# A change to a kernel

A Trainium2 kernel in Tile for eight cores. Each change is traced through the code before it is run; then its result is given, and at the end why.

## The inputs

From the reference program:

~~~python
kernel_name = 'mk_audio_tower_d1_tok_audfeat1024_r4_1b0c00'
~~~

The reference program's inputs, by name, type and shape, before any split over the cores:

~~~text
x: bfloat16 [16, 375, 256]
L0_tok_W: bfloat16 [256, 768]
L0_tok_b: bfloat16 [256]
L0_attn_Wi: bfloat16 [768, 256]
L0_attn_conv_w: bfloat16 [384, 1, 4]
L0_attn_conv_b: bfloat16 [384]
L0_attn_Wg: bfloat16 [768, 384]
L0_attn_bg: bfloat16 [768]
L0_attn_forget_base: bfloat16 [384]
L0_attn_Wo: bfloat16 [256, 384]
L0_ffn_w1: bfloat16 [1024, 256]
L0_ffn_b1: bfloat16 [1024]
L0_ffn_w2: bfloat16 [256, 1024]
L0_ffn_b2: bfloat16 [256]
~~~

## The kernel

This version passes the check below.

~~~python
from concourse import mybir, bass
from concourse.masks import make_identity
from concourse.replica_groups import get_cc_xor_peer_info
A = mybir.ActivationFunctionType
O = mybir.AluOpType
BF = mybir.dt.bfloat16
F = mybir.dt.float32
U16 = mybir.dt.uint16
ET = mybir.EngineType
NT = 369
TP = 123
def input_shard_spec():
    return {"x": (("core_a", "core_b", "hbm"), None, None)}
def kernel(tc, ins, outs):
    nc = tc.nc
    act, dve, pool, pe, sp = nc.scalar, nc.vector, nc.gpsimd, nc.tensor, nc.sync
    x = ins["x"][:, :, :].rearrange("b t f -> (b t) f")
    out_view = outs[0][:, :, :].rearrange("(r b) (j p) f -> b j p r f", r=8, p=TP)
    with (
        tc.tile_pool(name="p", bufs=1) as p,
        tc.tile_pool(name="w", bufs=4) as wk,
        tc.tile_pool(name="ps", bufs=1, space=bass.MemoryType.PSUM) as ps_pool,
        tc.manual_schedule(),
    ):
        warm = p.tile([128, 256], BF, name="warm")
        dve.memset(warm[:], 0.0)
        ident = p.tile([128, 128], BF, name="ident")
        make_identity(nc, ident[:])
        xT = [p.tile([128, 2, 384], BF, name=f"xT{b}") for b in range(2)]
        xoff = [0, 9]
        WT = p.tile([128, 6, 256], BF, name="WT")
        WiT = p.tile([128, 2, 768], BF, name="WiT")
        WgT = p.tile([128, 3, 768], BF, name="WgT")
        WoT = p.tile([128, 3, 256], BF, name="WoT")
        w1T = p.tile([128, 2, 1024], BF, name="w1T")
        w2T = p.tile([128, 8, 256], BF, name="w2T")
        sp.dma_start_transpose(xT[0][:], x[0:384, :])
        sp.dma_start_transpose(WT[:], ins["L0_tok_W"][:, :])
        rows = p.tile([20, 128], BF, name="rows")
        sp.dma_start(out=rows[14:20, :], in_=ins["L0_attn_bg"][:].rearrange("(c p) -> c p", p=128))
        sp.dma_start_transpose(xT[1][:], x[366:750, :])
        sp.dma_start_transpose(WiT[:], ins["L0_attn_Wi"][:, :])
        sp.dma_start_transpose(WgT[:], ins["L0_attn_Wg"][:, :])
        cw = p.tile([128, 3, 4], BF, name="cw")
        act.dma_start(out=cw[:], in_=ins["L0_attn_conv_w"][:, :, :].rearrange("(c p) o k -> p c (o k)", p=128))
        act.dma_start(out=rows[3:6, :], in_=ins["L0_attn_forget_base"][:].rearrange("(c p) -> c p", p=128))
        act.dma_start(out=rows[0:3, :], in_=ins["L0_attn_conv_b"][:].rearrange("(c p) -> c p", p=128))
        act.dma_start(out=rows[6:14, :], in_=ins["L0_ffn_b1"][:].rearrange("(c p) -> c p", p=128))
        tokb = p.tile([128, 256], BF, name="tokb")
        pool.memset(tokb[:], 0.0)
        act.dma_start(out=tokb[0:1], in_=ins["L0_tok_b"][:].unsqueeze(0))
        act.preload_act_table_set("natural_log_exp_and_others")
        bgr = p.tile([128, 768], BF, name="bgr")
        pool.memset(bgr[:], 0.0)
        b2bc = p.tile([128, 256], BF, name="b2bc")
        sp.dma_start(out=bgr[0:1], in_=ins["L0_attn_bg"][:].unsqueeze(0))
        sp.dma_start_transpose(w1T[:], ins["L0_ffn_w1"][:, :])
        sp.dma_start_transpose(w2T[:], ins["L0_ffn_w2"][:, :])
        sp.dma_start_transpose(WoT[:], ins["L0_attn_Wo"][:, :])
        sp.dma_start(out=b2bc[:], in_=ins["L0_ffn_b2"][:].partition_broadcast(128))
        ones = p.tile([128, NT], BF, name="ones")
        dve.memset(ones[:], 1.0)
        mhalf = p.tile([128, 1], F, name="mhalf")
        dve.memset(mhalf[:], -0.5)
        c1 = p.tile([128, 1], F, name="c1")
        dve.memset(c1[:], 1.0 + 1e-6)
        one = p.tile([128, 1], F, name="one")
        dve.memset(one[:], 1.0)
        o256 = p.tile([128, 128], BF, name="o256")
        dve.memset(o256[:], 1.0 / 256)
        o1024 = p.tile([128, 128], BF, name="o1024")
        dve.memset(o1024[:], 1.0 / 1024)
        gu = [p.tile([128, 3, 372], BF, name=f"gu{b}") for b in range(2)]
        for b in range(2):
            pool.memset(gu[b][:, :, 0:3], 0.0)
        h1 = [p.tile([TP, 3, 256], BF, name=f"h1_{b}") for b in range(2)]
        h2 = [p.tile([TP, 3, 256], BF, name=f"h2_{b}") for b in range(2)]
        hb = [p.tile([TP, 3, 256], F, name=f"hb_{b}") for b in range(2)]
        mine = [p.tile([TP, 3, 256], BF, name=f"mine_{b}") for b in range(2)]
        every = [[p.tile([TP, 8, 256], BF, name=f"every_{b}{j}") for j in range(3)] for b in range(2)]
        hn1T = [p.tile([128, 2, NT], BF, name=f"hn1T_{b}") for b in range(2)]
        hn2T = [p.tile([128, 2, NT], BF, name=f"hn2T_{b}") for b in range(2)]
        gg = [p.tile([128, 3, NT], BF, name=f"gg_{b}") for b in range(2)]
        uu = [p.tile([128, 3, NT], BF, name=f"uu_{b}") for b in range(2)]
        th = [p.tile([128, 3, NT], F, name=f"th_{b}") for b in range(2)]
        si = [p.tile([128, 3, NT], BF, name=f"si_{b}") for b in range(2)]
        al = [p.tile([128, 3, NT], F, name=f"al_{b}") for b in range(2)]
        a2 = [p.tile([128, 3, NT], F, name=f"a2_{b}") for b in range(2)]
        be = [p.tile([128, 3, NT], BF, name=f"be_{b}") for b in range(2)]
        xt = [p.tile([128, 3, NT], BF, name=f"xt_{b}") for b in range(2)]
        hs = [p.tile([128, 3, NT], BF, name=f"hs_{b}") for b in range(2)]
        y = [p.tile([128, 3, NT], BF, name=f"y_{b}") for b in range(2)]
        g1 = [p.tile([128, 8, NT], BF, name=f"g1_{b}") for b in range(2)]
        w1s = p.tile([128, 2, 1024], BF, name="w1s")
        w1a = p.tile([128, 2, 1024], BF, name="w1a")
        w2s = p.tile([128, 8, 256], BF, name="w2s")
        w2a = p.tile([128, 8, 256], BF, name="w2a")
        al1 = p.tile([128, 2, 512], BF, name="al1")
        al2 = p.tile([128, 256], BF, name="al2")
        cwf = p.tile([128, 3, 4], F, name="cwf")
        diag = p.tile([128, 12, 128], BF, name="diag")
        cols = p.tile([128, 20], F, name="cols")
        convb, fb, b1c = cols[:, 0:3], cols[:, 3:6], cols[:, 6:14]
        bgh = p.tile([128, 6], F, name="bgh")
        nabs = p.tile([128, 3], F, name="nabs")
        sps = p.tile([128, 3], F, name="sps")
        spl = p.tile([128, 3], F, name="spl")
        kk = p.tile([128, 3], F, name="kk")
        psum = ps_pool.tile([128, 8, 512], F, name="psum")
        ring = {"banks": [4, 5, 6, 7], "n": 0}
        def tm():
            bank = ring["banks"][ring["n"] % len(ring["banks"])]
            ring["n"] += 1
            return psum[:, bank]
        def set_ring(*banks):
            ring["banks"], ring["n"] = banks, 0
        class LN:
            def __init__(self, dst, res):
                self.dst = dst
                self.res = res
                self.h = tm()[0:TP, 0:256]
            def copy(self):
                act.copy(out=self.res, in_=self.h)
            def st1(self):
                self.st = wk.tile([TP, 6], F, name="st")
                dve.bn_stats(out=self.st[:], in_=self.h)
            def st2(self):
                self.mv = wk.tile([TP, 2], F, name="mv")
                dve.bn_aggr(out=self.mv[:], in_=self.st[:])
            def st3(self):
                self.rs = wk.tile([TP, 1], F, name="rs")
                dve.tensor_scalar(out=self.rs[:], in0=self.mv[:, 1:2], scalar1=1e-5, scalar2=None, op0=O.add)
                pool.tensor_tensor(out=self.rs[:], in0=self.rs[:], in1=mhalf[0:TP], op=O.pow)
            def stats(self):
                self.st1()
                self.st2()
                self.st3()
            def norm(self, src=None):
                self.hn = wk.tile([TP, 256], BF, name="hn")
                dve.tensor_scalar(out=self.hn[:], in0=self.res if src is None else src, scalar1=self.mv[:, 0:1], scalar2=self.rs[:], op0=O.subtract, op1=O.mult)
            def transpose(self):
                self.pt = tm().bitcast(BF)[:, 0:248].rearrange("p (k t) -> p k t", k=2)[:, :, 0:TP]
                for k in range(2):
                    pe.transpose(self.pt[:, k], self.hn[:, 128 * k:128 * (k + 1)], ident[0:TP, 0:TP])
            def evac(self, eng=None):
                if eng is act:
                    act.copy(out=self.dst, in_=self.pt)
                else:
                    dve.tensor_copy(out=self.dst, in_=self.pt)
        def stats2(ta, tb):
            ta.st1()
            tb.st1()
            ta.st2()
            tb.st2()
            ta.st3()
            tb.st3()
        def tok(b, j):
            t = LN(hn1T[b][:, :, TP * j:TP * (j + 1)], h1[b][:, j])
            for o in range(3):
                for k in range(2):
                    s = xoff[b] + 3 * o + TP * j
                    pe.matmul(t.h, xT[b][:, k, s:s + TP], WT[:, 2 * o + k, :], start=(o == 0 and k == 0), stop=False)
            pe.matmul(t.h, ones[:, 0:TP], tokb[:], start=False, stop=True)
            return t
        def warmup(n):
            pw = tm()
            for _ in range(n):
                pe.matmul(pw[:, 0:256], warm[:, 0:128], warm[:], start=True, stop=True)
        def fm(bank, *parts):
            for i, mm in enumerate(parts):
                for n, (l, r) in enumerate(mm):
                    pe.matmul(psum[:, bank + i, 0:NT], l, r, start=(n == 0), stop=(n == len(mm) - 1))
            return psum[:, bank:bank + len(parts), 0:NT]
        def mm_wi(b, c):
            return [(WiT[:, k, 128 * c:128 * (c + 1)], hn1T[b][:, k]) for k in range(2)]
        def mm_conv(b, c):
            return [(diag[:, 4 * c + k], gu[b][:, c, k:k + NT]) for k in range(4)]
        def mm_wg(b, c):
            bias = [] if b == 0 else [(bgr[:, 128 * c:128 * (c + 1)], ones[:])]
            return bias + [(WgT[:, k, 128 * c:128 * (c + 1)], uu[b][:, k]) for k in range(3)]
        def uu_evac(b, c, ps):
            dve.tensor_scalar(out=uu[b][:, c], in0=ps, scalar1=convb[:, c:c + 1], scalar2=None, op0=O.add)
        def uu_evac_act(b, c, ps):
            act.activation(out=uu[b][:, c], in_=ps, func=A.Identity, bias=convb[:, c:c + 1])
        def tanh(b, c, ps, bias=None):
            dst = th[b][:, c] if c < 3 else si[b][:, c - 3]
            if bias is None:
                act.activation(out=dst, in_=ps, func=A.Tanh, scale=0.5)
            else:
                act.activation(out=dst, in_=ps, func=A.Tanh, scale=0.5, bias=bias)
        def tanh2(b, c, ps):
            dst = th[b][:, c:c + 2] if c < 3 else si[b][:, c - 3:c - 1]
            act.activation(out=dst, in_=ps, func=A.Tanh, scale=0.5)
        def gated_u(b, eng, c0, c1_):
            eng.tensor_scalar(out=si[b][:, c0:c1_], in0=si[b][:, c0:c1_], scalar1=1.0, scalar2=None, op0=O.add)
            eng.tensor_tensor(out=si[b][:, c0:c1_], in0=si[b][:, c0:c1_], in1=uu[b][:, c0:c1_], op=O.mult)
        def alpha(b, c):
            act.activation(out=al[b][:, c], in_=th[b][:, c], func=A.Exp, scale=kk[:, c:c + 1], bias=kk[:, c:c + 1])
        def alpha2(b, c, eng=pool):
            eng.tensor_tensor(out=a2[b][:, c], in0=al[b][:, c], in1=al[b][:, c], op=O.mult)
        def beta(b, c0, c1_):
            act.activation(out=be[b][:, c0:c1_], in_=a2[b][:, c0:c1_], func=A.Sqrt, scale=-1.0, bias=c1[:])
        def make_xt(b, c0, c1_):
            dve.tensor_tensor(out=xt[b][:, c0:c1_], in0=be[b][:, c0:c1_], in1=si[b][:, c0:c1_], op=O.mult)
        def scan(b, c):
            dve.tensor_tensor_scan(out=hs[b][:, c], data0=al[b][:, c], data1=xt[b][:, c], initial=0.0, op0=O.mult, op1=O.add)
        def gate(b, c, eng=dve):
            eng.tensor_tensor(out=y[b][:, c], in0=gg[b][:, c], in1=hs[b][:, c], op=O.mult)
        def wo(b, j, t=None, cs=range(3)):
            if t is None:
                t = LN(hn2T[b][:, :, TP * j:TP * (j + 1)], h2[b][:, j])
                pe.matmul(t.h, ident[0:TP, 0:TP], h1[b][:, j], start=True, stop=False)
            for c in cs:
                pe.matmul(t.h, y[b][:, c, TP * j:TP * (j + 1)], WoT[:, c, :], start=False, stop=(c == 2))
            return t
        def ffn1(b, t0_, t1_, cs=range(8), banks=(0, 1, 2, 3)):
            n = t1_ - t0_
            for c in cs:
                ps = psum[:, banks[c % len(banks)], 0:n]
                for k in range(2):
                    pe.matmul(ps, w1s[:, k, 128 * c:128 * (c + 1)], hn2T[b][:, k, t0_:t1_], start=(k == 0), stop=(k == 1))
                act.activation(out=g1[b][:, c, t0_:t1_], in_=ps, func=A.Gelu, bias=b1c[:, c:c + 1])
        def add_b2(b, j):
            pool.tensor_tensor(out=hb[b][:, j], in0=h2[b][:, j], in1=b2bc[0:TP], op=O.add)
        def ffn2(b, j, ps, cs=range(8)):
            ps = ps[0:TP, 0:256]
            for c in cs:
                pe.matmul(ps, g1[b][:, c, TP * j:TP * (j + 1)], w2s[:, c], start=(c == 0), stop=(c == 7))
            if 7 in cs:
                return finish(b, j, ps)
        def ffn2_pair(b, j, bank, cs):
            for c in cs:
                for i in range(2):
                    pe.matmul(bank[0:TP, 256 * i:256 * i + 256], g1[b][:, c, TP * (j + i):TP * (j + i + 1)], w2s[:, c], start=(c == 0 and i == 0), stop=(c == 7 and i == 1))
            if 7 in cs:
                return [finish(b, j + i, bank[0:TP, 256 * i:256 * i + 256]) for i in range(2)]
        def finish(b, j, ps):
            return dve.tensor_tensor(out=mine[b][:, j], in0=ps, in1=hb[b][:, j], op=O.add)
        def sign1(dst, src):
            dve.tensor_scalar(out=dst, in0=src, scalar1=-(2.0 ** -126), scalar2=2.0 ** -126, op0=O.max, op1=O.min)
        def sign2(dst):
            dve.tensor_scalar(out=dst, in0=dst, scalar1=2.0 ** 126, scalar2=None, op0=O.mult)
        def magnitude(dst, src):
            dve.tensor_scalar(out=dst.bitcast(U16), in0=src.bitcast(U16), scalar1=0x7FFF, scalar2=None, op0=O.bitwise_and)
        warmup(18)
        dve.tensor_copy(out=cwf[:], in_=cw[:])
        for n in range(12):
            dve.tensor_scalar(out=diag[:, n], in0=ident[:], scalar1=cwf[:, n // 4, n % 4:n % 4 + 1], scalar2=None, op0=O.mult)
        t0 = [tok(0, 0)]
        pcol = psum[:, 0].bitcast(BF)[:, 0:20]
        pe.transpose(pcol, rows[:], ident[0:20, 0:20])
        dve.tensor_copy(out=cols[:], in_=pcol)
        dve.scalar_tensor_tensor(out=nabs[:], in0=fb, scalar=-1.0, in1=fb, op0=O.mult, op1=O.min)
        act.activation(out=sps[:], in_=nabs[:], func=A.Exp)
        act.activation(out=spl[:], in_=sps[:], func=A.Ln, bias=one[:])
        t0 += [tok(0, 1), tok(0, 2)]
        t0[0].stats()
        t0[0].copy()
        t0[1].stats()
        t0[1].copy()
        t0[2].st1()
        t0[2].copy()
        act.preload_act_table_set("gelu_and_others")
        t0[0].norm()
        t0[2].st2()
        t0[1].norm()
        t0[2].st3()
        t1 = [tok(1, 0)]
        t0[0].transpose()
        t0[0].evac()
        t1[0].st1()
        t1[0].copy()
        t1.append(tok(1, 1))
        t0[1].transpose()
        t0[1].evac()
        t0[2].norm()
        t1[0].st2()
        t0[2].transpose()
        t1.append(tok(1, 2))
        t1[1].st1()
        t1[1].copy()
        t0[2].evac()
        t1[0].st3()
        t1[1].st2()
        t1[2].st1()
        t1[2].copy()
        t1[1].st3()
        dve.scalar_tensor_tensor(out=kk[:], in0=fb, scalar=0.0, in1=spl[:], op0=O.max, op1=O.add)
        ps_a = fm(0, mm_wi(0, 3), mm_wi(0, 4))
        t1[2].st2()
        dve.tensor_copy(out=gu[0][:, 0, 3:372], in_=ps_a[:, 0])
        act.copy(out=gu[0][:, 1, 3:372], in_=ps_a[:, 1])
        t1[2].st3()
        t1[0].norm()
        t1[1].norm()
        ps_b = fm(2, mm_wi(0, 5), mm_wi(0, 0))
        act.copy(out=gu[0][:, 2, 3:372], in_=ps_b[:, 0])
        act.activation(out=gg[0][:, 0], in_=ps_b[:, 1], func=A.Gelu)
        ps_c = fm(0, mm_wi(0, 1), mm_wi(0, 2))
        act.activation(out=gg[0][:, 1:3], in_=ps_c, func=A.Gelu)
        set_ring(6, 7, 5)
        t1[2].norm()
        dve.tensor_scalar(out=kk[:], in0=kk[:], scalar1=-4.0, scalar2=None, op0=O.mult)
        dve.tensor_scalar(out=bgh[:], in0=cols[:, 14:20], scalar1=0.5, scalar2=None, op0=O.mult)
        for j in range(3):
            t1[j].transpose()
            t1[j].evac()
        ps_a = fm(2, mm_conv(0, 0), mm_conv(0, 1))
        uu_evac(0, 0, ps_a[:, 0])
        uu_evac_act(0, 1, ps_a[:, 1])
        act.preload_act_table_set("exp_and_others")
        ps_b = fm(4, mm_conv(0, 2))
        uu_evac(0, 2, ps_b[:, 0])
        ps_a = fm(0, mm_wi(1, 3), mm_wi(1, 4))
        ps_b = fm(6, mm_wi(1, 5))
        act.copy(out=gu[1][:, 0, 3:372], in_=ps_a[:, 0])
        dve.tensor_copy(out=gu[1][:, 1, 3:372], in_=ps_a[:, 1])
        dve.tensor_copy(out=gu[1][:, 2, 3:372], in_=ps_b[:, 0])
        magnitude(w1a[:], w1T[:])
        sign1(w1s[:], w1T[:])
        ps_a = fm(2, mm_wg(0, 0), mm_wg(0, 1))
        ps_b = fm(5, mm_wg(0, 2))
        ps_c = fm(0, mm_conv(1, 0))
        tanh(0, 0, ps_a[:, 0], bgh[:, 0:1])
        tanh(0, 1, ps_a[:, 1], bgh[:, 1:2])
        alpha(0, 0)
        alpha2(0, 0)
        tanh(0, 2, ps_b[:, 0], bgh[:, 2:3])
        alpha(0, 1)
        alpha2(0, 1)
        alpha(0, 2)
        alpha2(0, 2)
        magnitude(w2a[:], w2T[:])
        sign2(w1s[:])
        uu_evac(1, 0, ps_c[:, 0])
        ps_a = fm(6, mm_wg(0, 3), mm_wg(0, 4))
        tanh(0, 3, ps_a[:, 0], bgh[:, 3:4])
        tanh(0, 4, ps_a[:, 1], bgh[:, 4:5])
        ps_a = fm(4, mm_wg(0, 5))
        tanh(0, 5, ps_a[:, 0], bgh[:, 5:6])
        act.preload_act_table_set("sqrt_and_others")
        ps_c = fm(1, mm_conv(1, 1))
        sign1(w2s[:], w2T[:])
        dve.tensor_scalar(out=WoT[:], in0=WoT[:], scalar1=0.5, scalar2=None, op0=O.mult)
        uu_evac(1, 1, ps_c[:, 0])
        beta(0, 0, 1)
        beta(0, 1, 3)
        act.preload_act_table_set("exp_and_others")
        ps_c = fm(0, mm_conv(1, 2))
        gated_u(0, dve, 0, 3)
        uu_evac(1, 2, ps_c[:, 0])
        pa = [psum[:, 2], psum[:, 3]]
        for i in range(2):
            for k in range(2):
                pe.matmul(pa[i], o256[:], w1a[:, k, 512 * i:512 * (i + 1)], start=(k == 0), stop=(k == 1))
        ps_a = fm(0, mm_wg(1, 0), mm_wg(1, 1))
        ps_b = fm(7, mm_wg(1, 2))
        ps_c = fm(5, mm_wg(1, 3), mm_wg(1, 4))
        ps_d = fm(4, mm_wg(1, 5))
        tanh2(1, 0, ps_a)
        tanh(1, 2, ps_b[:, 0])
        for c in range(3):
            alpha(1, c)
        tanh2(1, 3, ps_c)
        tanh(1, 5, ps_d[:, 0])
        act.preload_act_table_set("sqrt_and_others")
        def scale_w1(k, i):
            pool.tensor_tensor(out=w1s[:, k, 512 * i:512 * (i + 1)], in0=w1s[:, k, 512 * i:512 * (i + 1)], in1=al1[:, i], op=O.mult)
        def scale_w2(q):
            pool.tensor_tensor(out=w2s[:, 2 * q:2 * q + 2], in0=w2s[:, 2 * q:2 * q + 2], in1=al2[:].unsqueeze(1).to_broadcast([128, 2, 256]), op=O.mult)
        dve.tensor_copy(out=al1[:, 0], in_=pa[0])
        scale_w1(0, 0)
        scale_w1(1, 0)
        make_xt(0, 0, 1)
        sign2(w2s[:])
        scan(0, 0)
        make_xt(0, 1, 3)
        gate(0, 0)
        scan(0, 1)
        gate(0, 1)
        scan(0, 2)
        alpha2(1, 0)
        alpha2(1, 1)
        dve.tensor_copy(out=al1[:, 1], in_=pa[1])
        gate(0, 2)
        set_ring(2, 3, 0)
        t0 = [wo(0, j, None, range(2)) for j in range(3)]
        for j in range(3):
            wo(0, j, t0[j], [2])
        alpha2(1, 2, dve)
        t0[0].st1()
        t0[1].st1()
        t0[0].st2()
        t0[2].st1()
        t0[0].st3()
        t0[1].st2()
        t0[2].st2()
        t0[1].st3()
        t0[2].st3()
        scale_w1(0, 1)
        scale_w1(1, 1)
        pal2 = psum[:, 1]
        for k in range(8):
            pe.matmul(pal2[:, 0:256], o1024[:], w2a[:, k], start=(k == 0), stop=(k == 7))
        gated_u(1, dve, 0, 3)
        dve.tensor_copy(out=al2[:], in_=pal2[:, 0:256])
        ps_a = fm(7, mm_wi(1, 0))
        ps_b = fm(5, mm_wi(1, 1), mm_wi(1, 2))
        set_ring(4, 1)
        t0[0].norm(t0[0].h)
        beta(1, 0, 1)
        beta(1, 1, 3)
        act.preload_act_table_set("gelu_and_others")
        act.activation(out=gg[1][:, 0], in_=ps_a[:, 0], func=A.Gelu)
        act.activation(out=gg[1][:, 1:3], in_=ps_b, func=A.Gelu)
        warmup(4)
        set_ring(4, 1)
        t0[0].transpose()
        t0[1].norm(t0[1].h)
        make_xt(1, 0, 1)
        t0[1].transpose()
        t0[2].norm(t0[2].h)
        scan(1, 0)
        t0[0].evac()
        t0[2].transpose()
        make_xt(1, 1, 3)
        t0[1].evac()
        t0[2].evac()
        scan(1, 1)
        for q in range(4):
            scale_w2(q)
        gate(1, 0)
        scan(1, 2)
        gate(1, 1)
        gate(1, 2)
        last = []
        fb0 = (1, 4, 7)
        ffn1(0, 0, NT, range(0, 4), fb0)
        for j in range(3):
            t0[j].copy()
        set_ring(2, 3, 0)
        t1 = [wo(1, j, None, range(2)) for j in range(3)]
        for j in range(3):
            wo(1, j, t1[j], [2])
        t1[0].st1()
        t1[0].copy()
        t1[1].st1()
        t1[0].st2()
        t1[2].st1()
        t1[0].st3()
        ffn1(0, 0, NT, [4], fb0)
        t1[1].copy()
        t1[2].copy()
        t1[1].st2()
        t1[2].st2()
        t1[1].st3()
        t1[2].st3()
        for c in range(5, 8):
            ffn1(0, 0, NT, [c], fb0)
            for k in range(2 * (c - 5), 2 * (c - 5) + 2):
                ffn2_pair(0, 0, psum[:, 6], [k])
                ffn2(0, 2, psum[:, 5], [k])
        for j in range(3):
            add_b2(0, j)
        t1[0].norm()
        t1[1].norm()
        set_ring(2, 3, 0)
        t1[0].transpose()
        t1[0].evac()
        t1[2].norm()
        t1[1].transpose()
        t1[1].evac()
        last += ffn2_pair(0, 0, psum[:, 6], [6, 7])
        t1[2].transpose()
        t1[2].evac()
        last.append(ffn2(0, 2, psum[:, 5], [6, 7]))
        for j in range(3):
            add_b2(1, j)
        fb1 = (7, 1, 4)
        T2 = 2 * TP
        ffn1(1, 0, T2, range(0, 4), fb1)
        for c in range(4, 8):
            ffn1(1, 0, T2, [c], fb1)
            ffn2(1, 0, psum[:, 2], [c - 4])
            ffn2(1, 1, psum[:, 3], [c - 4])
        for c in range(0, 4):
            ffn1(1, T2, NT, [c], fb1)
            ffn2(1, 0, psum[:, 2], [c + 4])
        ffn1(1, T2, NT, range(4, 6), fb1)
        ffn2(1, 1, psum[:, 3], range(4, 8))
        ffn1(1, T2, NT, range(6, 8), fb1)
        ffn2(1, 2, psum[:, 0])
        with tc.collective(replica_groups=[list(range(8))], shared_outs=[e[:] for ev in every for e in ev], sems=6) as cc:
            tc.add_manual_dep(
                cc.barrier_signals[0], last[0].ins.name,
                mybir.DependencyInfo(mybir.DependencyClass.Sync, mybir.DependencyReason.DATA),
                reason="ready once the weights' transposes are done")
            pieces = [[(0, 0)], [(0, 1)], [(0, 2)], [(1, 0)], [(1, 1)], [(1, 2)]]
            for arm in tc.SwitchCoreId([ET.Pool, ET.SP], n=512):
                r = arm.logical % 8
                if r == 0:
                    cc.wait_entry_barrier(synchronizes=[every[0][0][:]])
                    n = sum(get_cc_xor_peer_info(arm.logical ^ q, q, node_id_4=arm.node_id_4).peer_dma_mask.bit_count() for q in range(1, 8))
                    for i, piece in enumerate(pieces):
                        for b, j in piece:
                            sp.dma_start(out=out_view[b, j][:, 0:1], in_=mine[b][:, j].unsqueeze(1))
                        cc.wait_inc(cc.sems[i], n * len(piece), acquire=[every[b][j][:] for b, j in piece])
                        for b, j in piece:
                            sp.dma_start(out=out_view[b, j][:, 1:8], in_=every[b][j][:, 1:8])
                else:
                    pi = get_cc_xor_peer_info(arm.logical, r, node_id_4=arm.node_id_4)
                    for i, piece in enumerate(pieces):
                        for b, j in piece:
                            cc.remote_dma(every[b][j][:, r], mine[b][:, j], remote_sem=cc.sems[i], pid=pi.peer_pid, routing_id=pi.peer_routing_id, dma_engine_mask=pi.peer_dma_mask)
~~~

## The check

Each version is built for the chip and then run in the instruction-level simulator with its race detector on. The run must end, and the outputs must be finite and agree with the reference within bounds. A version can fail by a data race, a semaphore race, a deadlock, NaN or inf, wrong values, a read of memory that it has not written, or a refusal by the build. The simulator fills memory that was never written with NaN and refuses most reads of bytes that still belong to an earlier tile. Tile gives a tile its slot at its first write; tiles of one tag take their slots in the order in which the code first writes them, while other ready work may be reordered; a deadlock over slots is found when the kernel is built.

## Change 1, to the kernel above

~~~diff
--- before.py
+++ after.py
@@ -162,8 +162,8 @@
                     pe.matmul(t.h, xT[b][:, k, s:s + TP], WT[:, 2 * o + k, :], start=(o == 0 and k == 0), stop=False)
             pe.matmul(t.h, ones[:, 0:TP], tokb[:], start=False, stop=True)
             return t
-        def warmup(n):
-            pw = tm()
+        def warmup(n, bank=None):
+            pw = tm() if bank is None else psum[:, bank]
             for _ in range(n):
                 pe.matmul(pw[:, 0:256], warm[:, 0:128], warm[:], start=True, stop=True)
         def fm(bank, *parts):
@@ -191,9 +191,10 @@
         def tanh2(b, c, ps):
             dst = th[b][:, c:c + 2] if c < 3 else si[b][:, c - 3:c - 1]
             act.activation(out=dst, in_=ps, func=A.Tanh, scale=0.5)
-        def gated_u(b, eng, c0, c1_):
-            eng.tensor_scalar(out=si[b][:, c0:c1_], in0=si[b][:, c0:c1_], scalar1=1.0, scalar2=None, op0=O.add)
-            eng.tensor_tensor(out=si[b][:, c0:c1_], in0=si[b][:, c0:c1_], in1=uu[b][:, c0:c1_], op=O.mult)
+        def gated_u1(b):
+            dve.tensor_scalar(out=si[b][:], in0=si[b][:], scalar1=1.0, scalar2=None, op0=O.add)
+        def gated_u2(b):
+            dve.tensor_tensor(out=si[b][:], in0=si[b][:], in1=uu[b][:], op=O.mult)
         def alpha(b, c):
             act.activation(out=al[b][:, c], in_=th[b][:, c], func=A.Exp, scale=kk[:, c:c + 1], bias=kk[:, c:c + 1])
         def alpha2(b, c, eng=pool):
@@ -242,6 +243,10 @@
             dve.tensor_scalar(out=dst, in0=dst, scalar1=2.0 ** 126, scalar2=None, op0=O.mult)
         def magnitude(dst, src):
             dve.tensor_scalar(out=dst.bitcast(U16), in0=src.bitcast(U16), scalar1=0x7FFF, scalar2=None, op0=O.bitwise_and)
+        def scale_w1(k, i):
+            pool.tensor_tensor(out=w1s[:, k, 512 * i:512 * (i + 1)], in0=w1s[:, k, 512 * i:512 * (i + 1)], in1=al1[:, i], op=O.mult)
+        def scale_w2(q):
+            pool.tensor_tensor(out=w2s[:, 2 * q:2 * q + 2], in0=w2s[:, 2 * q:2 * q + 2], in1=al2[:].unsqueeze(1).to_broadcast([128, 2, 256]), op=O.mult)
         warmup(18)
         dve.tensor_copy(out=cwf[:], in_=cw[:])
         for n in range(12):
@@ -316,6 +321,7 @@
         act.copy(out=gu[1][:, 0, 3:372], in_=ps_a[:, 0])
         dve.tensor_copy(out=gu[1][:, 1, 3:372], in_=ps_a[:, 1])
         dve.tensor_copy(out=gu[1][:, 2, 3:372], in_=ps_b[:, 0])
+        pool.tensor_scalar(out=WoT[:], in0=WoT[:], scalar1=0.5, scalar2=None, op0=O.mult)
         magnitude(w1a[:], w1T[:])
         sign1(w1s[:], w1T[:])
         ps_a = fm(2, mm_wg(0, 0), mm_wg(0, 1))
@@ -339,20 +345,25 @@
         ps_a = fm(4, mm_wg(0, 5))
         tanh(0, 5, ps_a[:, 0], bgh[:, 5:6])
         act.preload_act_table_set("sqrt_and_others")
-        ps_c = fm(1, mm_conv(1, 1))
-        sign1(w2s[:], w2T[:])
-        dve.tensor_scalar(out=WoT[:], in0=WoT[:], scalar1=0.5, scalar2=None, op0=O.mult)
-        uu_evac(1, 1, ps_c[:, 0])
-        beta(0, 0, 1)
-        beta(0, 1, 3)
-        act.preload_act_table_set("exp_and_others")
-        ps_c = fm(0, mm_conv(1, 2))
-        gated_u(0, dve, 0, 3)
-        uu_evac(1, 2, ps_c[:, 0])
         pa = [psum[:, 2], psum[:, 3]]
         for i in range(2):
             for k in range(2):
                 pe.matmul(pa[i], o256[:], w1a[:, k, 512 * i:512 * (i + 1)], start=(k == 0), stop=(k == 1))
+        ps_c = fm(1, mm_conv(1, 1))
+        sign1(w2s[:], w2T[:])
+        sign2(w2s[:])
+        for i in range(2):
+            dve.tensor_copy(out=al1[:, i], in_=pa[i])
+            scale_w1(0, i)
+            scale_w1(1, i)
+        beta(0, 0, 1)
+        beta(0, 1, 3)
+        act.preload_act_table_set("exp_and_others")
+        uu_evac(1, 1, ps_c[:, 0])
+        gated_u1(0)
+        ps_c = fm(0, mm_conv(1, 2))
+        uu_evac(1, 2, ps_c[:, 0])
+        gated_u2(0)
         ps_a = fm(0, mm_wg(1, 0), mm_wg(1, 1))
         ps_b = fm(7, mm_wg(1, 2))
         ps_c = fm(5, mm_wg(1, 3), mm_wg(1, 4))
@@ -364,15 +375,7 @@
         tanh2(1, 3, ps_c)
         tanh(1, 5, ps_d[:, 0])
         act.preload_act_table_set("sqrt_and_others")
-        def scale_w1(k, i):
-            pool.tensor_tensor(out=w1s[:, k, 512 * i:512 * (i + 1)], in0=w1s[:, k, 512 * i:512 * (i + 1)], in1=al1[:, i], op=O.mult)
-        def scale_w2(q):
-            pool.tensor_tensor(out=w2s[:, 2 * q:2 * q + 2], in0=w2s[:, 2 * q:2 * q + 2], in1=al2[:].unsqueeze(1).to_broadcast([128, 2, 256]), op=O.mult)
-        dve.tensor_copy(out=al1[:, 0], in_=pa[0])
-        scale_w1(0, 0)
-        scale_w1(1, 0)
         make_xt(0, 0, 1)
-        sign2(w2s[:])
         scan(0, 0)
         make_xt(0, 1, 3)
         gate(0, 0)
@@ -381,15 +384,23 @@
         scan(0, 2)
         alpha2(1, 0)
         alpha2(1, 1)
-        dve.tensor_copy(out=al1[:, 1], in_=pa[1])
         gate(0, 2)
         set_ring(2, 3, 0)
         t0 = [wo(0, j, None, range(2)) for j in range(3)]
         for j in range(3):
             wo(0, j, t0[j], [2])
+        pal2 = psum[:, 1]
+        for k in range(8):
+            pe.matmul(pal2[:, 0:256], o1024[:], w2a[:, k], start=(k == 0), stop=(k == 7))
+        ps_a = fm(7, mm_wi(1, 0))
+        ps_b = fm(5, mm_wi(1, 1), mm_wi(1, 2))
         alpha2(1, 2, dve)
+        beta(1, 0, 1)
+        beta(1, 1, 3)
         t0[0].st1()
+        gated_u1(1)
         t0[1].st1()
+        gated_u2(1)
         t0[0].st2()
         t0[2].st1()
         t0[0].st3()
@@ -397,47 +408,46 @@
         t0[2].st2()
         t0[1].st3()
         t0[2].st3()
-        scale_w1(0, 1)
-        scale_w1(1, 1)
-        pal2 = psum[:, 1]
-        for k in range(8):
-            pe.matmul(pal2[:, 0:256], o1024[:], w2a[:, k], start=(k == 0), stop=(k == 7))
-        gated_u(1, dve, 0, 3)
-        dve.tensor_copy(out=al2[:], in_=pal2[:, 0:256])
-        ps_a = fm(7, mm_wi(1, 0))
-        ps_b = fm(5, mm_wi(1, 1), mm_wi(1, 2))
-        set_ring(4, 1)
-        t0[0].norm(t0[0].h)
-        beta(1, 0, 1)
-        beta(1, 1, 3)
+        make_xt(1, 0, 1)
+        scan(1, 0)
+        for j in range(3):
+            t0[j].copy()
         act.preload_act_table_set("gelu_and_others")
         act.activation(out=gg[1][:, 0], in_=ps_a[:, 0], func=A.Gelu)
         act.activation(out=gg[1][:, 1:3], in_=ps_b, func=A.Gelu)
-        warmup(4)
-        set_ring(4, 1)
-        t0[0].transpose()
-        t0[1].norm(t0[1].h)
-        make_xt(1, 0, 1)
-        t0[1].transpose()
-        t0[2].norm(t0[2].h)
-        scan(1, 0)
-        t0[0].evac()
-        t0[2].transpose()
-        make_xt(1, 1, 3)
-        t0[1].evac()
-        t0[2].evac()
-        scan(1, 1)
+        dve.tensor_copy(out=al2[:], in_=pal2[:, 0:256])
         for q in range(4):
             scale_w2(q)
+        set_ring(4, 1)
+        t0[0].norm()
+        make_xt(1, 1, 3)
+        t0[1].norm()
+        scan(1, 1)
+        t0[0].transpose()
+        warmup(5, 3)
+        t0[1].transpose()
+        warmup(6, 3)
+        t0[0].evac()
+        t0[2].norm()
         gate(1, 0)
+        t0[1].evac()
         scan(1, 2)
+        t0[2].transpose()
+        t0[2].evac(act)
+        warmup(3, 3)
         gate(1, 1)
         gate(1, 2)
         last = []
         fb0 = (1, 4, 7)
+        def out0(k):
+            last.extend(ffn2_pair(0, 0, psum[:, 6], [k]) or [])
+            i = ffn2(0, 2, psum[:, 5], [k])
+            if i is not None:
+                last.append(i)
+        def out1(c):
+            ffn2(1, 0, psum[:, 2], [c])
+            ffn2(1, 1, psum[:, 3], [c])
         ffn1(0, 0, NT, range(0, 4), fb0)
-        for j in range(3):
-            t0[j].copy()
         set_ring(2, 3, 0)
         t1 = [wo(1, j, None, range(2)) for j in range(3)]
         for j in range(3):
@@ -455,40 +465,41 @@
         t1[2].st2()
         t1[1].st3()
         t1[2].st3()
-        for c in range(5, 8):
-            ffn1(0, 0, NT, [c], fb0)
-            for k in range(2 * (c - 5), 2 * (c - 5) + 2):
-                ffn2_pair(0, 0, psum[:, 6], [k])
-                ffn2(0, 2, psum[:, 5], [k])
+        ffn1(0, 0, NT, [5], fb0)
+        out0(0)
+        out0(1)
+        ffn1(0, 0, NT, [6], fb0)
+        out0(2)
+        out0(3)
         for j in range(3):
             add_b2(0, j)
+        set_ring(2, 3, 0)
         t1[0].norm()
+        t1[0].transpose()
         t1[1].norm()
-        set_ring(2, 3, 0)
-        t1[0].transpose()
         t1[0].evac()
+        ffn1(0, 0, NT, [7], fb0)
+        out0(4)
         t1[2].norm()
         t1[1].transpose()
         t1[1].evac()
-        last += ffn2_pair(0, 0, psum[:, 6], [6, 7])
+        out0(5)
         t1[2].transpose()
         t1[2].evac()
-        last.append(ffn2(0, 2, psum[:, 5], [6, 7]))
         for j in range(3):
             add_b2(1, j)
         fb1 = (7, 1, 4)
         T2 = 2 * TP
-        ffn1(1, 0, T2, range(0, 4), fb1)
+        ffn1(1, 0, T2, range(0, 2), fb1)
+        out0(6)
+        ffn1(1, 0, T2, range(2, 4), fb1)
+        out0(7)
         for c in range(4, 8):
             ffn1(1, 0, T2, [c], fb1)
-            ffn2(1, 0, psum[:, 2], [c - 4])
-            ffn2(1, 1, psum[:, 3], [c - 4])
-        for c in range(0, 4):
-            ffn1(1, T2, NT, [c], fb1)
-            ffn2(1, 0, psum[:, 2], [c + 4])
-        ffn1(1, T2, NT, range(4, 6), fb1)
-        ffn2(1, 1, psum[:, 3], range(4, 8))
-        ffn1(1, T2, NT, range(6, 8), fb1)
+            out1(c - 4)
+        for c in range(4):
+            ffn1(1, T2, NT, [2 * c, 2 * c + 1], fb1)
+            out1(c + 4)
         ffn2(1, 2, psum[:, 0])
         with tc.collective(replica_groups=[list(range(8))], shared_outs=[e[:] for ev in every for e in ev], sems=6) as cc:
             tc.add_manual_dep(
~~~

### Trace

**Step 1. Hunks in order.**
- `warmup(n, bank=None)`: optional fixed bank.
- `gated_u` is split into `gated_u1` and `gated_u2`, whole-tile, on DVE: `si`, `uu`.
- `scale_w1`/`scale_w2` definitions move up.
- `WoT` halving moves from DVE to Pool, and earlier.
- `pa` matmuls (banks 2, 3), `al1` copies, `scale_w1` and `sign2(w2s)` move before the block-0 betas.
- `pal2` (bank 1) and the `mm_wi(1, 0..2)` projections (banks 7, 5, 6), `beta(1)` and the gating of block 1 move up beside the `t0` statistics.
- `t0[j].copy()` moves before `norm()`, which now reads `h2`; `evac(act)` is used; filler goes to bank 3.
- `out0`/`out1` interleave the FFN differently; `last` is filled inside `out0`.

**Step 2. Names.** Is a removed name still called? `gated_u(0, dve, 0, 3)` and `gated_u(1, dve, 0, 3)` are both deleted, and the new definitions cover all four calls. `scale_w1` reads `w1s` and `al1`, allocated above it. `out0` uses `last`, bound two lines before its definition.

**Step 3. Pool halving of `WoT`.** `pool.tensor_scalar(out=WoT[:], ...)` has SBUF operands only, so the Trainium skill's ban on PSUM for this engine is not touched. The writer is `sp.dma_start_transpose(WoT[:], ...)`, issued far earlier; the first reader is `wo(0, ...)`, later in the text. The DVE halving is deleted, so the factor 0.5 is applied once. Pool waits on a DMA that depends on none of Pool's later work.

**Step 4. Banks 2 and 3 around `pa`.** Their previous contents are `fm(2, mm_wg(0, 0), mm_wg(0, 1))`, read by `tanh(0, 0, ...)` and `tanh(0, 1, ...)` above. `pa[0]` and `pa[1]` are each closed by k = 1, then copied to `al1[:, 0]` and `al1[:, 1]`. The next writers are `wo(0, 0)` and `wo(0, 1)` under `set_ring(2, 3, 0)`, after both copies. `w1a` was written by `magnitude(w1a[:], w1T[:])`, and `sign2(w1s[:])` precedes every `scale_w1`; the four calls (k, i) cover the four quarters once each.

**Step 5. Rebinding of `ps_c`.** Could `uu_evac(1, 1, ...)` read the wrong bank? The order is `ps_c = fm(1, mm_conv(1, 1))`, then `uu_evac(1, 1, ps_c[:, 0])`, then `ps_c = fm(0, mm_conv(1, 2))`, then `uu_evac(1, 2, ...)`. Bank 1 goes to channel 1 and bank 0 to channel 2. Bank 0's old content, `mm_conv(1, 0)`, was evacuated by `uu_evac(1, 0, ...)`. All three `uu[1]` channels precede `mm_wg(1, ...)`.

**Step 6. Gating and activation tables.** `gated_u1(0)` follows `tanh(0, 5)`, and `gated_u2(0)` precedes `make_xt(0, 0, 1)`. For block 1, `tanh2(1, 3)` and `tanh(1, 5)` precede both halves, and `make_xt(1, 0, 1)` follows.
ACT's order is sqrt, `beta(0)`, exp, tanh and Exp, sqrt, `beta(1)`, three copies, gelu. A copy sits in every set, as the Trainium skill's ScalarE page says. `alpha2(1, 2, dve)` and the Pool squares precede `beta(1, ...)`, so `a2[1]` is complete.

**Step 7. Banks 1, 5, 6, 7.** Before `pal2`, bank 1 held `mm_wg(1, 1)`, read by `tanh2(1, 0, ps_a)`. Bank 7 was read by `tanh(1, 2)`, and banks 5 and 6 by `tanh2(1, 3, ps_c)`. `ps_a` and `ps_b` are not rebound before the Gelus. `pal2` is copied to `al2` before `t0[1].transpose()` takes bank 1. `w2a` and `w2s` are finished by `magnitude` and `sign2` above, and the four `scale_w2` calls cover chunks 0–7 before any `ffn2`.

**Step 8. `t0` norm and the filler.** `norm()` reads `self.res`, which is `h2[0][:, j]`. Who writes it? `t0[j].copy()`, three times, before `t0[0].norm()`. The value is now rounded to bf16, as it is for `t1`, so the difference is small.
`warmup(5, 3)` overwrites bank 3, which held `t0[1].h`. Its readers are `t0[1].st1()` and `t0[1].copy()`, both earlier, and nothing reads `.h` afterwards. The next owner, `wo(1, 1)`, opens with `start=True`.

**Step 9. Ring (4, 1).** The transposes take 4, 1, 4, since the explicit bank leaves the ring's counter alone. `t0[0].evac()` stands before `t0[2].transpose()`, so bank 4 is free. Bank 4 earlier held `mm_wg(1, 5)`, read by `tanh(1, 5)`. `evac(act)` copies bf16 PSUM to bf16 SBUF; the skill allows ScalarE reads of any dtype there. `ffn1(0, ...)` on banks 1, 4, 7 follows all three evacuations and the Gelu read of bank 7.

**Step 10. Slots of `wk`, four per tag.** Counting from zero, the `wo(0)` group uses `hn` 6–8, needing 2–4 released; their transposes ran long before. `mv` 10 (`t1[1]`) needs `mv` 6, last read by `t0[0].norm()`, which precedes it. `hn` 10 needs `hn` 6, read by `t0[0].transpose()`, also earlier. `st` is consumed promptly. No first write stands before the release it needs.

**Step 11. `out0` by hand.** k = 0 and 1 follow chunk 5; 2 and 3 follow chunk 6; 4 follows chunk 7; 5 comes between `t1` transposes; 6 and 7 come inside block 1. Each `g1[0]` chunk exists by then. In bank 6, `start` is set only at c = 0, i = 0; half i = 1 finds cleared bits and overwrites, then both accumulate. That is the one-`first_mm` idiom of the skill's PSUM page. No other matmul touches bank 5 or 6 between k = 0 and k = 7. At k = 7, `finish` runs three times after `add_b2(0, j)`, and `last` becomes three instructions; earlier trips give `None or []`.

**Step 12. `t1` and `out1`.** `t1[j]` transposes into banks 2, 3, 0 after its `copy` and statistics; `norm` reads `h2[1]`. Evacuations precede `ffn2(1, 0)` on 2, `ffn2(1, 1)` on 3 and `ffn2(1, 2)` on 0.
The first loop runs c = 4..7 with `out1(0..3)`; the second runs c = 0..3 with tail chunks (0,1), (2,3), (4,5), (6,7) and `out1(4..7)`. Each output sums eight chunks in order. `ffn2(1, 2, psum[:, 0])` follows all eight tail chunks, and `add_b2(1, j)` precedes each finish.

**Step 13. Collective.** `last[0]` is still the finish of (0, 0). It depends on `w2s`, `w1s` and `WoT` through `hb` and `g1`, so the weights' transposes precede the ready signal. Nothing earlier waits on that signal.

**Step 14. Weighing.** Each moved read still follows its writer, and every reused bank follows its last reader in program order, which Tile turns into waits. The riskiest new access is the bank 3 filler over `t0[1].h`, closed by `t0[j].copy()` together with `t0[0].norm()`, `t0[1].norm()` and `t0[2].norm()` reading `h2`. The forecast is a pass.

Verdict before the run: it passes the check (chance of passing: 91 in 100).

### Result

The version passed the check.

## Why change 1 passed

A near version read memory that it had not written, or went out of bounds:

~~~text
concourse.bass_interp.WorkerFailure: Worker process crashed during simulation: 1 (exit code 1), 2 (exit code 1), 3 (exit code 1), 4 (exit code 1), 5 (exit code 1), 6 (exit code 1), 7 (exit code 1), 8 (exit code 1)
Worker 1 raised RuntimeError: Attempt to read data for sbuf tensor be_1_191 (id: 60) accessed memory that's uninitialized
(The other workers' errors are in this exception's `raised`, and on stderr.)
~~~

From that version to this one (the hunks that bear on the fault; 8 others are left out):

~~~diff
--- before.py
+++ after.py
@@ -394,18 +396,19 @@
         ps_b = fm(5, mm_wi(1, 1), mm_wi(1, 2))
         alpha2(1, 2, dve)
-        gated_u(1, dve, 0, 3)
+        beta(1, 0, 1)
+        beta(1, 1, 3)
         t0[0].st1()
+        gated_u1(1)
         t0[1].st1()
+        gated_u2(1)
         t0[0].st2()
         t0[2].st1()
         t0[0].st3()
         t0[1].st2()
+        t0[2].st2()
+        t0[1].st3()
+        t0[2].st3()
         make_xt(1, 0, 1)
-        t0[1].st3()
-        t0[2].st2()
         scan(1, 0)
-        t0[2].st3()
-        beta(1, 0, 1)
-        beta(1, 1, 3)
         for j in range(3):
             t0[j].copy()
~~~

The tightest place is block 1's gate chain, moved up beside the `t0` statistics. `make_xt(1, 0, 1)` multiplies `be[1][:, 0:1]` by `si[1]`. `be[1]` is a single-buffer tile whose only writers are `beta(1, 0, 1)` and `beta(1, 1, 3)`. In this version both stand right after `alpha2(1, 2, dve)`, ahead of `make_xt(1, 0, 1)`, so the read has a writer to depend on. `gated_u1(1)` and `gated_u2(1)` also stand ahead of it, and the three squares into `a2[1]` stand ahead of the betas.

The near version put `make_xt(1, 0, 1)` and `scan(1, 0)` first and the two betas after `t0[2].st3()`. Its message, "sbuf tensor be_1_191" accessed while "uninitialized", names the tile `be_1`; the printed lines put one reader of `be[1]`, `make_xt(1, 0, 1)`, before both betas there. The rule follows from the check's text and the message: in straight code such as this, a read written ahead of its tile's first writer finds unwritten memory, or bytes that still belong to an earlier tile. Semaphores drawn from program order cannot supply a value written later.

The original kernel also had both betas ahead of `make_xt(1, 0, 1)`. Bank reuse holds too: `t0[1].copy()` and `t0[1].st1()` precede `warmup(5, 3)` on bank 3.

The trace in hindsight. The forecast was right. No step's conclusion is false; step 13 only misstates one route, since `w2s` reaches `finish` through the `ffn2` matmuls in `ps`, not through `hb` or `g1`. The decisive order was only half written down: step 6 shows `a2[1]` complete before the betas and `make_xt(1, 0, 1)` after the gating, but never pairs `beta(1, 0, 1)` with the `be[1]` read. Step 14's "Each moved read still follows its writer" covers it only in general, and ranks the bank 3 filler as riskiest. The closures of steps 8, 9 and 11 recount correctly: transposes on banks 4, 1, 4, `t0[1].h` in bank 3, and `last` ending with three instructions. The pass settles those doubts for the simulator; nothing was run on a chip.

To carry over. When a change moves a consumer and its producers up among other work on several engines, list every operand of the moved consumer and find the line that first writes each one above it, here `be[1]` as well as `si[1]`.
